# A change to a kernel

A Trainium2 kernel in raw Bass. Each change is traced through the code before it is run; then its result is given, and at the end why.

## The inputs

From the reference program:

~~~python
kernel_name = 'mk_macaron_d2_jaxref_r8_bc59e0'
~~~

The reference program's inputs, by name, type and shape:

~~~text
L0_attn_x: float32 [8, 256, 128]
L0_attn_w_in: float32 [8, 16, 16]
L0_attn_b_in: float32 [8, 16]
L0_attn_w_a: float32 [8, 16, 16]
L0_attn_b_a: float32 [8, 16]
L0_attn_a_param: float32 [128]
L0_ffn_Wr: float32 [8, 128]
L0_ffn_W1: float32 [8, 512, 128]
L0_ffn_b1: float32 [8, 512]
L0_ffn_W2: float32 [8, 128, 512]
L0_ffn_b2: float32 [8, 128]
L1_attn_Wqkv: float32 [128, 384]
L1_attn_bqkv: float32 [384]
L1_attn_Wproj: float32 [128, 128]
L1_attn_bproj: float32 [128]
L1_attn_w1: float32 [1, 32]
L1_attn_b1: float32 [32]
L1_attn_w2: float32 [32, 16]
L1_attn_b2: float32 [16]
L1_attn_c_param: float32 []
L1_attn_L_multiplier: float32 []
L1_ffn_Wqkv: float32 [6, 128, 3072]
L1_ffn_q_scale: float32 [6, 64]
L1_ffn_k_scale: float32 [6, 64]
L1_ffn_Wo: float32 [6, 1024, 128]
L1_ffn_ln_g: float32 [6, 128]
L1_ffn_ln_b: float32 [6, 128]
L1_ffn_W1: float32 [6, 128, 682]
L1_ffn_b1: float32 [6, 682]
L1_ffn_W2: float32 [6, 341, 128]
L1_ffn_b2: float32 [6, 128]
~~~

## The kernel

This version passes the check below. Parts that the changes do not touch are left out, as marked.

~~~python
import numpy as np
import concourse.bass as bass
from concourse import mybir
from contextlib import ExitStack
FP32 = mybir.dt.float32
BF16 = mybir.dt.bfloat16
FP32R = mybir.dt.float32r
ALU = mybir.AluOpType
ACT = mybir.ActivationFunctionType
AX = mybir.AxisListType
P = 128
B, T = 8, 256
# ... lines 13 to 16 left out
BIG = 1.0e30
# ... lines 18 to 21 left out
NH, HD, BW = 16, 8, 32
HV = HD + 2
INIT_L = 512.0
DEPTH, HEADS, DH, WIN = 6, 16, 64, 32
INNER = HEADS * DH
DI = int(P * 4 * 2 / 3)
HG = 4
# ... lines 29 to 40 left out
def layer_norm_block(nc, res, src, dst, add_shifted=None):
    bank, avg, eps = res["bank"], res["avg"], res["eps"]
    with ExitStack() as ctx:
# ... lines 44 to 56 left out
        with nc.Block() as block:
            @block.tensor
            def _(pe):
                for c in range(NC):
                    if add_shifted is not None:
# ... lines 62 to 69 left out
            def _(dve):
                if add_shifted is not None:
# ... lines 72 to 120 left out
def moe_phase(nc, res, d, M, XN):
    bank, ident = res["bank"], res["ident"]
    with ExitStack() as ctx:
# ... lines 124 to 151 left out
        up, act_d, down, weighed, added = sem("moe_up"), sem("moe_act"), sem("moe_down"), sem("moe_weighed"), sem("moe_added")
# ... lines 153 to 156 left out
        with nc.Block() as block:
# ... lines 158 to 176 left out
            def _(act):
                act.wait_ge(dch, 2)
                nc.scalar.activation(pr[:, :, :], lg[:, :, :], ACT.Exp).then_inc(lgd, 1)
                for q in range(TILES // 4):
                    act.wait_ge(combT_d, q + 1)
                    nc.scalar.activation(combT[:, q * CH:(q + 1) * CH], bank[1 + q][0:EXPERTS, :],
                                         ACT.Copy).then_inc(combT_e, 1)
            @block.vector
            def _(dve):
# ... lines 186 to 190 left out
                L = bank[0][:, 0:TE].rearrange("p (t e) -> p t e", e=EXPERTS)
# ... lines 192 to 220 left out
        with nc.Block() as block:
# ... lines 222 to 236 left out
            def _(pe):
# ... lines 238 to 245 left out
                def out(e, par, c, first):
# ... lines 247 to 252 left out
                    i.then_inc(down, 1)
# ... lines 254 to 267 left out
            def _(act):
                def gelus(e, par, c, first):
                    if not (first and c < 2 and par == 0):
                        act.wait_ge(down, idx(e, c) - 1)
                    if c == 0:
                        act.wait_ge(w_ld[par], (e - par) * 24 + 48)
                    for f in range(FB):
                        act.wait_ge(up, idx(e, c) * FB + (f + 1))
                        nc.scalar.activation(H[:, c % 2, f * CH:(f + 1) * CH], bank[f][:, :], ACT.Gelu,
                                             bias=bb[:, par, f:f + 1]).then_inc(act_d, 1)
                def pair(k, first):
                    for par in range(2):
                        for c in range(NC):
                            gelus(k * 2 + par, par, c, first)
# ... lines 282 to 285 left out
            def _(dve):
                def weigh(k, par, c, first):
                    e = k * 2 + par
                    if c == 0:
                        dve.wait_ge(cb_ld[par], k * 16 + 16)
                        dve.wait_ge(w_ld[par], k * 48 + 48)
                    dve.wait_ge(down, idx(e, c) + 1)
                    if not (first and par == 0 and c < 2):
                        dve.wait_ge(added, idx(e, c) - 1)
                    nc.vector.scalar_tensor_tensor(out=tmp[:, c % 2, :], in0=bank[4 + c % 2][:, :],
                                                   scalar=bb[:, par, FB:FB + 1], in1=cbc[:, par, c * CH:(c + 1) * CH],
                                                   op0=ALU.add, op1=ALU.mult).then_inc(weighed, 1)
                for par in range(2):
                    for c in range(NC):
                        weigh(0, par, c, True)
                with dve.Fori(1, EXPERTS // 2) as k:
                    for par in range(2):
                        for c in range(NC):
                            weigh(k, par, c, False)
# ... lines 305 to 321 left out
    bank = res["bank"]
# ... lines 323 to 430 left out
def local_transformer_phase(nc, res, d, X):
    bank, avg, eps, ident = res["bank"], res["avg"], res["eps"], res["ident"]
    A, TB, V_, PT_, F_, W_ = bank[0:2], bank[2], bank[2], bank[5], bank[6], bank[7]
# ... lines 434 to 437 left out
    with ExitStack() as ctx:
# ... lines 439 to 463 left out
        vv = sb("lt_vv", [P, 2, 2, HG * DH])
# ... lines 465 to 477 left out
        qkp, sqd, rotd, padd, ssd, qkd, tT, tE = [[sem(f"lt_{n}{t}") for t in range(2)] for n in (
            "qkp", "sqd", "rotd", "padd", "ssd", "qkd", "tT", "tE")]
        vmd, lnd, y0d, newt, rnd = [sem("lt_" + n) for n in ("vmd", "lnd", "y0d", "newt", "rnd")]
        simd, mskd, mxd, expd, rdd, pnd = [sem("lt_" + n) for n in ("simd", "mskd", "mxd", "expd", "rdd", "pnd")]
        ptT, ptE, pvd, oTe, wod, xup = [sem("lt_" + n) for n in ("ptT", "ptE", "pvd", "oTe", "wod", "xup")]
        vp, vE, vst, xcd, xsd = [sem("lt_" + n) for n in ("vp", "vE", "vst", "xcd", "xsd")]
# ... lines 484 to 486 left out
        fg, fgd, fa, fhd, fy, fx = [sem("lt_f" + n) for n in ("g", "gd", "a", "hd", "y", "x")]
# ... lines 488 to 499 left out
        def high_group(act, layer, j):
            act.wait_ge(wrld[j], layer * 16 + 16)
            nc.scalar.activation(wh[:, j * GROUPCOLS:(j + 1) * GROUPCOLS], wraw[:, j, :], ACT.Copy).then_inc(whigh, 1)
# ... lines 503 to 506 left out
        def high_up(act, layer):
# ... lines 508 to 510 left out
            nc.scalar.activation(w1h[:, :], w1[:, :], ACT.Copy).then_inc(w1high, 1)
# ... lines 512 to 514 left out
        with nc.Block() as block:
            @block.sync
            def _(sp):
# ... lines 518 to 522 left out
                sp.dma_start(d["v_scratch"][:, 0:WIN, :].rearrange("n p c -> p n c"),
                             vv[0:WIN, :, :, :].rearrange("p n t c -> p (n t) c")).then_inc(ist, 16)
# ... lines 525 to 548 left out
            def _(pool):
                nc.gpsimd.memset(vv[0:WIN, :, :, :], 0.0).then_inc(ipad, 1)
# ... lines 551 to 554 left out
        def unit(layer, s):
            while s < 0:
                layer, s = layer - 1, s + UL
            while s >= UL:
                layer, s = layer + 1, s - UL
            if isinstance(layer, int) and not 0 <= layer < DEPTH:
                return None
            return layer, s
        def back(u, k):
            return unit(u[0], u[1] - k)
        def ahead(u, k):
            return unit(u[0], u[1] + k) or (DEPTH - 1, UL - 1)
        def pair(layer, p):
            u = unit(layer, p * UP)
            return u and (u[0], u[1] // UP)
        def chunk(layer, s, after):
            return None if (s - after) % UP else pair(layer, (s - after) // UP)
        def next_layer(layer, s, after, j):
            u = unit(layer, s - after - j)
            return None if u is None or u[1] or (isinstance(layer, int) and layer == DEPTH) else u[0] + 1
        def upto(eng, s, u, n=1, per=1):
            if u is not None:
                eng.wait_ge(s, u[0] * (UL * per) + (u[1] * per + n))
        def upto_pair(eng, s, c, n=1, per=1):
            if c is not None:
                eng.wait_ge(s, c[0] * (NP * per) + (c[1] * per + n))
        def level(eng, u):
            if u is None or isinstance(u[0], int):
# ... lines 583 to 587 left out
        def stream(eng, slot, tail):
            for s in range(UL):
                slot(0, s)
            for layer in range(1, DEPTH):
                for s in range(UL):
                    slot(layer, s)
            for s in range(tail):
                slot(DEPTH, s)
# ... lines 596 to 601 left out
        with nc.Block() as block:
            @block.sync
            def _(sp):
                def spread(u):
                    k = u[1] % 4
                    upto(sp, vE, u)
                    rows = d["v_scratch"][k, WIN:WIN + T, :]
                    sp.dma_start(rows.rearrange("(t p) c -> p t c", t=2), vv[:, u[1] % 2, :, :]).then_inc(vst, 16)
                    upto(sp, vst, u, 16, 16)
                    for r in range(2):
                        windows = bass.AP(tensor=rows.tensor, offset=k * (WIN + T) * HG * DH + r * 2 * DH,
                                          ap=[[HG * DH, 2 * WIN], [WIN * HG * DH, 8], [1, 2 * DH]])
                        sp.dma_start(vw[64 * r:64 * r + 64, k, :, :], windows).then_inc(vld[k], 16)
                def reload(layer, s):
                    later = running(layer)
                    if s == 17:
                        for j in range(GJ):
                            sp.wait_ge(wlow, layer * GJ + (j + 1))
                            load_group(sp, layer + 1, j)
                    if later and 2 <= s < 2 + GJ:
                        upto(sp, wod, unit(layer, s - 2 - GJ))
                        load_output_group(sp, layer, s - 2)
                    if later and s == 6:
                        sp.wait_ge(w1low, layer)
                        load_columns(sp, w1, "lt_w1", layer, 0, w1ld)
                    if later and s == 8:
                        sp.wait_ge(fn2, layer * NP)
                        load_columns(sp, fva, "lt_fv", layer, 0, fvald)
# ... lines 630 to 636 stand in the diff
                        sp.wait_ge(fx, layer * (4 * NP))
                        load_columns(sp, fvo, "lt_fv", layer, 2, fvold)
# ... lines 639 to 650 stand in the diff
            def _(pe):
                def project(u, t):
                    j, half = u[1] % GJ, batch(u) % 2
                    x = xh[:, half, t, :], xl[:, half, t, :]
                    if j == 0:
                        pe.wait_ge(xsd, u[0] * B + (batch(u) + 1))
                    if u[1] < GJ:
                        pe.wait_ge(wlow, u[0] * GJ + (j + 1))
                    upto(pe, sqd[t], back(u, 1))
                    upto(pe, rotd[t], back(u, 1), 2, 2)
                    c = slice(j * GROUPCOLS, j * GROUPCOLS + 512)
                    exact_product(nc, A[t][:, :], x, (wh[:, c], wl[:, c])).then_inc(qkp[t], 1)
# ... lines 663 to 677 stand in the diff
                                            (xh[:, half, t, :], xl[:, half, t, :]), (wh[:, c], wl[:, c]))
                    ins.then_inc(vp, 1)
                def scores(u):
                    par = u[1] % 2
                    here, read, taken = level(pe, u), level(pe, back(u, 1)), level(pe, back(u, 3))
                    pe.wait_ge(xsd, 1)
                    pe.wait_ge(tE[0], here)
                    pe.wait_ge(tE[1], here)
                    if read is not None:
                        pe.wait_ge(mskd, read)
                    if taken is not None:
                        pe.wait_ge(oTe, taken)
# ... lines 690 to 699 left out
                def turn_weights(u):
                    pe.wait_ge(vld[u[1] % 4], u[0] * (UL * 8) + (u[1] // 4 * 32 + 32))
                    if u[1] % UP == 5:
                        upto_pair(pe, fgd, pair(u[0], (u[1] - 13) // UP), 2, 3)
                    upto(pe, pnd, u)
                    upto(pe, ptE, back(u, 1))
# ... lines 706 to 709 left out
                def weigh(u):
                    k = u[1] % 4
                    read, taken, turned = level(pe, ahead(u, 2)), level(pe, back(u, 1)), level(pe, u)
                    pe.wait_ge(xsd, 1)
                    pe.wait_ge(ptE, turned)
                    if taken is not None:
                        pe.wait_ge(oTe, taken)
                    if read is not None:
# ... lines 718 to 727 left out
                    ins.then_inc(pvd, 1)
                def merge(u):
# ... lines 730 to 733 left out
                    if j == 0 and unit(u[0], u[1] - 1):
# ... lines 735 to 739 left out
                def mean(c):
                    upto_pair(pe, fhd, pair(c[0], c[1] - 1), 2, 3)
                    pe.wait_ge(xup, c[0] * (2 * B) + (4 * c[1] + 4))
                    nc.tensor.matmul(two(F_[:, :]), avg[:, :], xs(c), start=True, stop=True).then_inc(fmean, 1)
                def variance(c):
                    upto_pair(pe, fhd, pair(c[0], c[1] - 1), 3, 3)
                    upto_pair(pe, fsq, c)
                    nc.tensor.matmul(F_[:, :], avg[:, :], sqf[:, :], start=True, stop=True).then_inc(fvar, 1)
                def gate(c, k):
                    o, n = DB[k]
                    upto_pair(pe, flo, c)
                    if k == 0:
                        upto_pair(pe, fx, pair(c[0], c[1] - 1), 4, 4)
                    elif k == 1:
                        upto(pe, ptE, unit(c[0], UP * c[1] + 12))
                    else:
                        upto_pair(pe, fgd, c, 1, 3)
# ... lines 757 to 759 left out
                    exact_product(nc, into[0:n, :], (w1h[:, DI + o:DI + o + n], w1l[:, DI + o:DI + o + n]),
                                  (rh[:, :], rl[:, :])).then_inc(fg, 1)
                def linear(c, k):
                    o, n = DB[k]
                    if k == 0:
                        upto_pair(pe, fgd, c, 3, 3)
                    elif k == 1:
                        upto_pair(pe, fhd, c, 1, 3)
                    else:
                        upto_pair(pe, fdev, pair(c[0], c[1] + 1), 1, 1)
                        if pair(c[0], c[1] + 1) is None:
                            upto_pair(pe, fhd, c, 2, 3)
                    exact_product(nc, F_[0:n, :], (w1h[:, o:o + n], w1l[:, o:o + n]), (rh[:, :], rl[:, :])).then_inc(fa, 1)
                def down(c):
                    upto_pair(pe, flog, pair(c[0], c[1] + 1), 1, 1)
                    if c[1] == 0:
                        pe.wait_ge(w2ld, c[0] * 16 + 16)
                    upto_pair(pe, fhd, c, 3, 3)
                    for k, (o, n) in enumerate(DB):
                        ins = nc.tensor.matmul(F_[:, :], w2[0:n, k * P:(k + 1) * P], hh[0:n, k, :], start=(k == 0), stop=(k == 2))
# ... lines 780 to 828 stand in the diff
                def square_of(u, t):
                    upto(act, qkp[t], u)
                    upto(act, ssd[t], back(u, 1))
                    nc.scalar.activation(sq[:, t, :], A[t][:, :], ACT.Square).then_inc(sqd[t], 1)
                def take_turned(u, t):
                    upto(act, tT[t], u)
                    upto(act, simd, back(u, 2))
                    nc.scalar.activation(qkT[:, u[1] % 2, :, WIN + t * P:WIN + (t + 1) * P],
                                         TB.rearrange("p (a n) -> p a n", a=4), ACT.Copy).then_inc(tE[t], 1)
                def first_guess(u):
                    par = u[1] % 2
                    upto(act, vmd, u)
                    nc.scalar.activation(y0[:, par, :], vm[:, par, :], ACT.Ln, scale=2.0 ** 20).then_inc(lnd, 1)
                    upto(act, lnd, u)
                    upto(act, rnd, back(u, 2))
                    nc.scalar.activation(y0[:, par, :], y0[:, par, :], ACT.Exp, scale=-0.5,
                                         bias=res["ln1024"][:, 0:1]).then_inc(y0d, 1)
                def exponentials(u, e):
                    par = u[1] % 2
                    upto(act, mxd, u)
                    upto(act, rdd, back(u, 2))
                    for c in range(4 * e, 4 * e + 4):
                        p = pb[:, u[1] % 4, c, :]
                        ins = nc.scalar.activation(p, p, ACT.Exp, bias=mx[:, par, c:c + 1], accum_out=sm[:, par, c:c + 1])
                    ins.then_inc(expd, 1)
                def take_weights(u):
                    upto(act, ptT, u)
# ... lines 856 to 861 stand in the diff
                    nc.scalar.activation(oT[:, u[1] % 2, :, :], O2, ACT.Copy).then_inc(oTe, 1)
                def square_deviation(c):
                    upto_pair(act, fdev, c)
                    nc.scalar.activation(sqf[:, :], dev[:, :], ACT.Square).then_inc(fsq, 1)
                def inverse_deviation(c):
                    upto_pair(act, fvar, c)
                    nc.scalar.activation(sqf[:, :], F_[:, :], ACT.Ln, bias=eps[:, 0:1]).then_inc(flog, 1)
                    upto_pair(act, flog, c)
                    upto_pair(act, flo, pair(c[0], c[1] - 1))
                    nc.scalar.activation(rs[:, :], sqf[:, :], ACT.Exp, scale=-0.5).then_inc(frs, 1)
                def high(c):
                    upto_pair(act, fn2, c)
                    upto_pair(act, fa, pair(c[0], c[1] - 1), 3, 3)
                    nc.scalar.activation(rh[:, :], rs[:, :], ACT.Copy).then_inc(fhi, 1)
                def gelus(c):
# ... lines 877 to 883 stand in the diff
                    nc.scalar.preload_act_table_set("natural_log_exp_and_others")
                def slot(L, s):
                    u0, u1, u2, u3, u5 = unit(L, s), unit(L, s - 1), unit(L, s - 2), unit(L, s - 3), unit(L, s - 5)
                    if s == 15 and running(L):
# ... lines 888 to 921 stand in the diff
                        high_group(act, next_layer(L, s, 30, 1), 1)
                    if next_layer(L, s, 30, 2) is not None:
                        high_group(act, next_layer(L, s, 30, 2), 2)
                    if next_layer(L, s, 30, 3) is not None:
                        high_group(act, next_layer(L, s, 30, 3), 3)
                nc.scalar.preload_act_table_set("natural_log_exp_and_others")
                stream(act, slot, 10)
            @block.vector
            def _(dve):
                def table(u, t, cs):
                    o = (2 * t + cs) * 2 * DH
# ... lines 933 to 935 left out
                def sine(u, t):
                    upto(dve, sqd[t], u)
                    upto(dve, padd[t], back(u, 1))
                    a4 = A[t][:, :].rearrange("p (w h u c) -> p w h u c", w=2, u=2, c=DH // 2)
                    o4 = t2[:, t, :].rearrange("p (w h u c) -> p w h u c", w=2, u=2, c=DH // 2)
                    s4 = table(u, t, 1).rearrange("p (w u c) -> p w u c", w=2, u=2).unsqueeze(2).to_broadcast([P, 2, HG, 2, DH // 2])
                    nc.vector.tensor_tensor(o4, a4[:, :, :, ::-1, :], s4, ALU.mult).then_inc(rotd[t], 1)
                def cosine(u, t):
                    upto(dve, sqd[t], u)
                    upto(dve, tT[t], back(u, 2))
                    c3 = table(u, t, 0).rearrange("p (w c) -> p w c", w=2).unsqueeze(2).to_broadcast([P, 2, HG, DH])
                    nc.vector.tensor_tensor(t1[:, u[1] % 2, t, :].rearrange("p (w h c) -> p w h c", w=2, c=DH),
                                            A[t][:, :].rearrange("p (w h c) -> p w h c", w=2, c=DH), c3, ALU.mult).then_inc(rotd[t], 1)
                def lengths(u, t):
                    upto(dve, sqd[t], u)
                    nc.vector.tensor_reduce(ss[:, u[1] % 2, 8 * t:8 * t + 8], sq[:, t, :].rearrange("p (h c) -> p h c", c=DH),
                                            AX.X, ALU.add).then_inc(ssd[t], 1)
                def floor(u):
                    upto(dve, ssd[0], u)
                    upto(dve, ssd[1], u)
                    upto(dve, rnd, back(u, 2))
                    nc.vector.tensor_tensor(vm[:, u[1] % 2, :], ss[:, u[1] % 2, :], res["tiny"][:, :], ALU.max).then_inc(vmd, 1)
                def mask_scores(u):
                    upto(dve, simd, u)
                    upto(dve, ptT, back(u, 4))
                    nc.vector.tensor_tensor(pb[:, u[1] % 4, :, :].rearrange("p (e g) k -> p e g k", e=2), S2,
                                            mask[:, :, :].unsqueeze(1).to_broadcast([P, 2, 4, 2 * WIN]), ALU.add).then_inc(mskd, 1)
                def maxima(u):
                    upto(dve, mskd, u)
                    upto(dve, expd, back(u, 2), 2, 2)
                    nc.vector.tensor_reduce(mx[:, u[1] % 2, :], pb[:, u[1] % 4, :, :], AX.X, ALU.max, negate=True).then_inc(mxd, 1)
                def inverse_sums(u):
# ... lines 968 to 978 stand in the diff
                        x = X[lo:lo + 64, batch(u) * XS + sh:batch(u) * XS + sh + T]
                        nc.vector.tensor_tensor(x, W_[lo:lo + 64, 0:T], x, ALU.add).then_inc(xup, 1)
                def deviation(c):
                    upto_pair(dve, fmean, c)
                    nc.vector.tensor_tensor(two(dev[:, :]), xs(c), two(F_[:, :]), ALU.subtract).then_inc(fdev, 1)
                def normalise(c):
                    upto_pair(dve, frs, c)
                    if c[1] == 0:
                        dve.wait_ge(fvald, c[0] * 16 + 16)
                    nc.vector.tensor_tensor(rs[:, :], dev[:, :], rs[:, :], ALU.mult).then_inc(fn1, 1)
                    upto_pair(dve, fn1, c)
                    nc.vector.tensor_scalar(rs[:, :], rs[:, :], fva[:, 0:1], fva[:, 1:2], ALU.mult, ALU.add).then_inc(fn2, 1)
                def product(c, k):
                    o, n = DB[k]
                    if c[1] == 0 and k == 0:
                        dve.wait_ge(fvlld, c[0] * 16 + 16)
                    upto_pair(dve, fa, c, k + 1, 3)
                    upto_pair(dve, fgd, c, k + 1, 3)
                    upto_pair(dve, fy, pair(c[0], c[1] - 1))
                    nc.vector.scalar_tensor_tensor(out=hh[0:n, k, :], in0=F_[0:n, :], scalar=fvl[0:n, k:k + 1],
                                                   in1=gl[0:n, k, :], op0=ALU.add, op1=ALU.mult).then_inc(fhd, 1)
                def update(c):
                    if c[1] == 0:
                        dve.wait_ge(fvold, c[0] * 16 + 16)
                    upto_pair(dve, fy, c)
                    for i in range(2):
                        for lo, sh in ((0, 0), (64, 1)):
                            b = 2 * c[1] + i
                            x = X[lo:lo + 64, b * XS + sh:b * XS + sh + T]
# ... lines 1008 to 1054 stand in the diff
            def _(pool):
                def split_batch(layer, b):
                    half = b % 2
                    x = X[:, b * XS:b * XS + T]
                    nc.gpsimd.tensor_copy(xh[:, half, :, :].rearrange("p t n -> p (t n)"), x).then_inc(xcd, 1)
                    nc.gpsimd.tensor_copy(xc[:, :], x).then_inc(xcd, 1)
                    pool.wait_ge(xcd, layer * (2 * B) + (2 * b + 2))
                    nc.gpsimd.tensor_tensor(xl[:, half, :, :].rearrange("p t n -> p (t n)"), xc[:, :],
                                            xh[:, half, :, :].rearrange("p t n -> p (t n)").bitcast(FP32),
                                            ALU.subtract).then_inc(xsd, 1)
                def next_batch(u):
                    if u[1] % GJ == 1:
                        n = unit(u[0], u[1] - 1 + GJ)
                        if n is None:
                            return
                        read, c = level(pool, back(u, 2)), pair(n[0] - 1, n[1] // UP)
                        ready = c and level_pair(pool, c)
                        pool.wait_ge(xsd, 1)
                        if read is not None:
                            pool.wait_ge(vp, read)
                        if ready is not None:
# ... lines 1076 to 1081 left out
                def newton(u):
                    par = u[1] % 2
                    upto(pool, y0d, u)
                    nc.gpsimd.tensor_tensor(ya[:, par, :], y0[:, par, :], y0[:, par, :], ALU.mult).then_inc(newt, 1)
                    upto(pool, newt, u, 1, 3)
                    nc.gpsimd.tensor_tensor(yb[:, par, :], ya[:, par, :], vm[:, par, :], ALU.mult).then_inc(newt, 1)
                    upto(pool, newt, u, 2, 3)
                    nc.gpsimd.tensor_tensor(ya[:, par, :], yb[:, par, :], res["three"][:, :], ALU.subtract).then_inc(newt, 1)
                    upto(pool, newt, u, 3, 3)
                    nc.gpsimd.tensor_tensor(rn[:, par, :], ya[:, par, :], y0[:, par, :], ALU.mult).then_inc(rnd, 1)
                def normalise_qk(u, t):
                    upto(pool, rnd, u)
                    upto(pool, padd[t], u)
                    o = t1[:, u[1] % 2, t, :].rearrange("p (h c) -> p h c", c=DH)
                    nc.gpsimd.tensor_tensor(o, o, rn[:, u[1] % 2, 8 * t:8 * t + 8].unsqueeze(2).to_broadcast([P, 8, DH]),
                                            ALU.mult).then_inc(qkd[t], 1)
                def normalise_weights(u):
                    upto(pool, rdd, u)
                    o = pb[:, u[1] % 4, :, :]
                    nc.gpsimd.tensor_tensor(o, o, rd[:, u[1] % 2, :].unsqueeze(2).to_broadcast([P, 8, 2 * WIN]),
                                            ALU.mult).then_inc(pnd, 1)
                def low(c):
                    upto_pair(pool, fhi, c)
# ... lines 1105 to 1129 stand in the diff
                        low_group(pool, next_layer(L, s, 30, 1), 1)
                    if next_layer(L, s, 30, 2) is not None:
                        low_group(pool, next_layer(L, s, 30, 2), 2)
                    if next_layer(L, s, 30, 3) is not None:
                        low_group(pool, next_layer(L, s, 30, 3), 3)
                split_batch(0, 0)
                stream(pool, slot, 9)
        clear(nc, sems)
def fire_attention_phase(nc, res, d, M, XN):
    bank, ident = res["bank"], res["ident"]
    C = 3 * P
    GA, GT = 12, 4
    RM = T + 4 * (T // 4 - 1)
    ROFF = RM - T
    with ExitStack() as ctx:
# ... lines 1145 to 1167 left out
        vv = sb("fa_vv", [P, 2, 2, NH, HV])
        S = sb("fa_S", [P, 4, 512])
# ... lines 1170 to 1178 left out
        with nc.Block() as block:
# ... lines 1180 to 1191 left out
            def _(pool):
                nc.gpsimd.memset(w2[:, :], 0.0).then_inc(zd, 1)
                nc.gpsimd.memset(vv[:, :, :, :, :], 1.0)
# ... lines 1195 to 1269 left out
        ptT, ptE, pvd = [sem("fa_" + n) for n in ("ptT", "ptE", "pvd")]
        xbd, projd, qE, kzd, vE = [sem("fa_" + n) for n in ("xbd", "projd", "qE", "kzd", "vE")]
# ... lines 1272 to 1274 left out
        def back(g, k):
            b, i = g
            i -= k
            while i < 0:
                b, i = b - 1, i + G2
            return None if isinstance(b, int) and b < 0 else (b, i)
        def upto(eng, s, q):
            if q is not None:
                eng.wait_ge(s, q[0] * G2 + (q[1] + 1))
# ... lines 1284 to 1286 left out
        def tile_end(q):
            if q is None or q[1] % GA not in (GT - 1, GA - 1):
# ... lines 1289 to 1294 left out
        def pipeline(eng, slot):
            for i in range(G2):
                slot((0, i), True)
            with eng.Fori(1, B // 2) as b:
                for i in range(G2):
                    slot((b, i), True)
            for i in range(YPR + 1):
                slot((B // 2, i), False)
        def at(g, k, live):
            q = back(g, k)
            return q if q is not None and (live or q[0] == B // 2 - 1 and isinstance(q[0], int)) else None
        with nc.Block() as block:
            @block.gpsimd
            def _(pool):
                def slot(g, live):
# ... lines 1310 to 1315 left out
                    if q is not None:
# ... lines 1317 to 1321 left out
                pipeline(pool, slot)
            @block.tensor
            def _(pe):
                def slot(g, live):
                    if live and g[1] % GA == 1:
                        par = g[1] // GA
                        pe.wait_ge(xbd, g[0] * 2 + (par + 1))
                        if par or not isinstance(g[0], int):
                            pe.wait_ge(kzd, (g[0] * 2 + par) * 4)
                            pe.wait_ge(vE, g[0] * 2 + par)
# ... lines 1332 to 1340 left out
                    if q is not None:
                        upto(pe, expd, q)
                        upto(pe, ptE, back(q, 2))
# ... lines 1344 to 1348 left out
                    if q is not None:
# ... lines 1350 to 1352 left out
                        upto(pe, addd, back(q, 2))
# ... lines 1354 to 1358 left out
                    if tl is not None:
# ... lines 1360 to 1363 left out
                    if tl is not None:
# ... lines 1365 to 1368 left out
                    if q is not None:
# ... lines 1370 to 1372 left out
                        if first:
                            tb = tile_end((q[0], q[1] - q[1] % GA + (GT - 1 if t == 0 else GA - 1)))
                            upto_tile(pe, ond, tb, 1)
                            pe.wait_ge(vE, q[0] * 2 + (par + 1))
                        for k in range(nh):
                            o = bank[4][:, (h0 + k) * HV:(h0 + k + 1) * HV]
                            for kt in range(t + 1):
                                ins = nc.tensor.matmul(o, pT[:, q[1] % 2, k * (t + 1) + kt, :], vv[:, par, kt, h0 + k, :],
                                                       start=(kt == 0), stop=(kt == t), skip_group_check=True)
                        ins.then_inc(pvd, 1)
                pipeline(pe, slot)
            @block.scalar
            def _(act):
                def slot(g, live):
# ... lines 1387 to 1392 left out
                    if q is not None:
                        upto(act, ptT, q)
                        upto(act, pvd, back(q, 2))
                        nc.scalar.activation(pT[:, q[1] % 2, :, :], bank[2 + q[1] % 2][:, :].rearrange("p (h q) -> p h q", h=4),
                                             ACT.Copy).then_inc(ptE, 1)
                    q = at(g, SIM, live)
                    if q is not None:
# ... lines 1400 to 1403 left out
                    if tl is not None:
                        upto_tile(act, oTd, tl)
                        nc.scalar.activation(oT[:, :], bank[5][:, 0:P], ACT.Copy).then_inc(oTe, 1)
                    tl = tile_end(at(g, YPR, live))
                    if tl is not None:
# ... lines 1409 to 1411 left out
                pipeline(act, slot)
            @block.vector
            def _(dve):
                def slot(g, live):
                    i, par = g[1] % GA, g[1] // GA
                    if live and i == 1:
                        dve.wait_ge(projd, g[0] * 4 + (2 * par + 2))
                        nc.vector.tensor_tensor(vv[:, par, :, :, 0:HD],
                                                bank[7][:, 0:T].rearrange("p (t h c) -> p t h c", t=2, h=NH),
                                                bv[:, :].rearrange("p (h c) -> p h c", h=NH).unsqueeze(1)
                                                .to_broadcast([P, 2, NH, HD]), ALU.add).then_inc(vE, 1)
# ... lines 1423 to 1432 left out
                    if q is not None:
# ... lines 1434 to 1436 left out
                        upto(dve, ptT, back(q, 4))
# ... lines 1438 to 1443 left out
                    if tl is not None:
                        o = bank[4][:, 0:NH * HV].rearrange("p (h c) -> p h c", h=NH)
                        upto(dve, pvd, q)
# ... lines 1447 to 1453 left out
                    if tl is not None:
# ... lines 1455 to 1457 left out
                pipeline(dve, slot)
# ... lines 1459 to 1463 left out
        ps = ctx.enter_context(nc.psum_tensor("ps", [P, 8, 512], FP32))
        bank = [ps[:, i, :] for i in range(8)]
# ... lines 1466 to 1533 left out
def mask_constants():
# ... lines 1535 to 1537 left out
    first, later = [np.where(m, 0.0, -BIG) for m in (own | prev & (q >= WIN), own | prev)]
    return np.concatenate([first, first, later, later], 1).astype(np.float32)
# ... lines 1540 to 1592 left out
~~~

## The check

Each version is built for the chip and then run in the instruction-level simulator with its race detector on. The run must end, and the outputs must be finite and agree with the reference within bounds. A version can fail by a data race, a semaphore race, a deadlock, NaN or inf, wrong values, a read of memory that it has not written, or a refusal by the build. The simulator fills memory that was never written with NaN and refuses most reads of bytes that still belong to an earlier tile. The race detector takes semaphore waits and drains, with what follows from them, as order. Queue order serves between TensorE's matmuls and transposes, except in the row-tile case below; on another engine it does not order a compute instruction's write after an earlier compute instruction's read, whatever the distance. It also counts as data races, when nothing orders them, two engines on one PSUM bank and 32-partition quadrant, reads included; two matmuls from different row tiles of one tiling mode into one bank and quadrant; and two Pool instructions in which different Q7 cores both read or both write the same 16 partitions, the cores being counted from each operand's start partition. A wait on an engine's compute instruction covers its earlier compute instructions. Most reads of SBUF or PSUM bytes last written under another tensor's name are refused, padding included.

## Change 1, to the kernel above

~~~diff
--- before.py
+++ after.py
@@ -630,7 +630,7 @@
                     if later and s == 10:
                         sp.wait_ge(fgd, layer * (3 * NP))
                         load_columns(sp, fvg, "lt_fv", layer, 6, fvgld)
-                    if later and s == 14:
+                    if later and s == 15:
                         sp.wait_ge(fhd, layer * (3 * NP))
                         load_columns(sp, fvl, "lt_fv", layer, 3, fvlld)
                     if later and s == 16:
@@ -639,12 +639,12 @@
                         sp.wait_ge(fy, layer * NP)
                         load_columns(sp, w2, "lt_w2", layer, 0, w2ld)
                 def slot(L, s):
-                    u2 = unit(L, s - 2)
+                    u1 = unit(L, s - 1)
                     if not isinstance(L, int) or L < DEPTH:
                         reload(L, s)
-                    if u2:
-                        spread(u2)
-                stream(sp, slot, 2)
+                    if u1:
+                        spread(u1)
+                stream(sp, slot, 1)
                 for j in range(GJ):
                     sp.wait_ge(wrld[j], 16 * (DEPTH + 1))
             @block.tensor
@@ -663,15 +663,19 @@
                 def turn(u, t):
                     upto(pe, qkd[t], u)
                     if t == 0:
-                        upto(pe, vE, back(u, 1))
+                        upto(pe, tE[1], back(u, 1))
+                        if unit(u[0], u[1] - 1) is None:
+                            upto(pe, vE, u)
                     else:
-                        upto(pe, tE[0], u)
+                        upto(pe, vE, ahead(u, 1))
+                        if unit(u[0], u[1] + 1) is None:
+                            upto(pe, tE[0], u)
                     for q in range(4):
                         ins = nc.tensor.transpose(TB[:, q * P:(q + 1) * P], t1[:, u[1] % 2, t, q * P:(q + 1) * P], ident[:, :])
                     ins.then_inc(tT[t], 1)
                 def values(u):
                     j, half = u[1] % GJ, batch(u) % 2
-                    upto(pe, tE[1], u)
+                    upto(pe, tE[0], back(u, 1))
                     c = slice(j * GROUPCOLS + 512, (j + 1) * GROUPCOLS)
                     for t in range(2):
                         ins = exact_product(nc, V_[:, t * HG * DH:(t + 1) * HG * DH],
@@ -780,49 +784,51 @@
                     ins.then_inc(fy, 1)
                 def slot(L, s):
                     u0, u1, u2, u5 = unit(L, s), unit(L, s - 1), unit(L, s - 2), unit(L, s - 5)
-                    c = chunk(L, s, 23)
-                    if c:
-                        down(c)
                     if u5:
                         turn_weights(u5)
+                    if u0:
+                        project(u0, 0)
+                    if u1:
+                        values(u1)
                     c = chunk(L, s, 18)
                     if c:
-                        linear(c, 0)
+                        linear(c, 1)
+                    if u5:
+                        weigh(u5)
+                    if u2:
+                        turn(u2, 1)
+                    c = chunk(L, s, 17)
+                    if c:
+                        gate(c, 0)
                     c = chunk(L, s, 13)
                     if c:
                         mean(c)
                     if u0:
-                        project(u0, 0)
                         project(u0, 1)
-                    c = chunk(L, s, 18)
-                    if c:
-                        linear(c, 1)
-                    if u2:
-                        turn(u2, 1)
-                    if u5:
-                        weigh(u5)
                     c = chunk(L, s, 17)
                     if c:
                         gate(c, 1)
-                    c = chunk(L, s, 17)
-                    if c:
-                        gate(c, 0)
-                    c = chunk(L, s, 21)
-                    if c:
-                        linear(c, 2)
                     c = chunk(L, s, 14)
                     if c:
                         variance(c)
-                    if u2:
-                        values(u2)
-                        scores(u2)
                     if u5:
                         merge(u5)
-                    c = chunk(L, s, 17)
-                    if c:
-                        gate(c, 2)
                     if u1:
                         turn(u1, 0)
+                    c = chunk(L, s, 17)
+                    if c:
+                        gate(c, 2)
+                    c = chunk(L, s, 21)
+                    if c:
+                        linear(c, 2)
+                    if u2:
+                        scores(u2)
+                    c = chunk(L, s, 17)
+                    if c:
+                        linear(c, 0)
+                    c = chunk(L, s, 23)
+                    if c:
+                        down(c)
                 stream(pe, slot, 16)
             @block.scalar
             def _(act):
@@ -856,6 +862,11 @@
                     upto(act, pvd, back(u, 2))
                     nc.scalar.activation(pT[:, u[1] % 2, :, :], PT_.rearrange("p (c q) -> p c q", c=4),
                                          ACT.Copy).then_inc(ptE, 1)
+                def take_values(u):
+                    upto(act, vp, u)
+                    upto(act, vst, back(u, 2), 16, 16)
+                    upto(act, pvd, back(u, 4))
+                    nc.scalar.activation(vv[:, u[1] % 2, :, :], V_.rearrange("p (t c) -> p t c", t=2), ACT.Copy).then_inc(vE, 1)
                 def take_output(u):
                     upto(act, pvd, u)
                     upto(act, wod, back(u, 2))
@@ -877,7 +888,7 @@
                     if c[1] == 0:
                         act.wait_ge(fvgld, c[0] * 16 + 16)
                     for k, (o, n) in enumerate(DB):
-                        upto_pair(act, fg, c, (2, 1, 3)[k], 3)
+                        upto_pair(act, fg, c, (1, 2, 3)[k], 3)
                         upto_pair(act, fhd, pair(c[0], c[1] - 1), k + 1, 3)
                         into = PT_ if k == 1 else F_
                         nc.scalar.activation(gl[0:n, k, :], into[0:n, :], ACT.Gelu, bias=fvg[0:n, k:k + 1]).then_inc(fgd, 1)
@@ -888,34 +899,36 @@
                         high_up(act, L)
                     if u5:
                         take_weights(u5)
+                    if u1:
+                        first_guess(u1)
                     c = chunk(L, s, 16)
                     if c:
                         high(c)
-                    c = chunk(L, s, 14)
-                    if c:
-                        square_deviation(c)
+                    if u1:
+                        take_values(u1)
                     if u0:
                         square_of(u0, 0)
-                    if u1:
-                        first_guess(u1)
+                    if u5:
+                        take_output(u5)
                     if u2:
                         take_turned(u2, 1)
+                    c = chunk(L, s, 13)
+                    if c:
+                        square_deviation(c)
+                    if u3:
+                        exponentials(u3, 0)
                     if u0:
                         square_of(u0, 1)
-                    if u5:
-                        take_output(u5)
+                    c = chunk(L, s, 17)
+                    if c:
+                        gelus(c)
                     c = chunk(L, s, 14)
                     if c:
                         inverse_deviation(c)
-                    if u3:
-                        exponentials(u3, 0)
-                    c = chunk(L, s, 17)
-                    if c:
-                        gelus(c)
+                    if u1:
+                        take_turned(u1, 0)
                     if u3:
                         exponentials(u3, 1)
-                    if u1:
-                        take_turned(u1, 0)
                     if next_layer(L, s, 30, 0) is not None:
                         high_group(act, next_layer(L, s, 30, 0), 0)
                     if next_layer(L, s, 30, 1) is not None:
@@ -968,11 +981,6 @@
                     upto(dve, expd, u, 2, 2)
                     upto(dve, pnd, back(u, 2))
                     nc.vector.reciprocal(rd[:, u[1] % 2, :], sm[:, u[1] % 2, :]).then_inc(rdd, 1)
-                def take_values(u):
-                    upto(dve, vp, u)
-                    upto(dve, vst, back(u, 2), 16, 16)
-                    upto(dve, pvd, back(u, 4))
-                    nc.vector.tensor_copy(vv[:, u[1] % 2, :, :], V_.rearrange("p (t c) -> p t c", t=2)).then_inc(vE, 1)
                 def update_x(u):
                     upto(dve, wod, u)
                     for lo, sh in ((0, 0), (64, 1)):
@@ -1008,47 +1016,44 @@
                             nc.vector.scalar_tensor_tensor(out=x, in0=F_[lo:lo + 64, i * T:(i + 1) * T], scalar=fvo[lo:lo + 64, 0:1],
                                                            in1=x, op0=ALU.add, op1=ALU.add).then_inc(fx, 1)
                 def slot(L, s):
-                    u0, u1, u2, u3, u4, u5 = unit(L, s), unit(L, s - 1), unit(L, s - 2), unit(L, s - 3), unit(L, s - 4), unit(L, s - 5)
-                    c = chunk(L, s, 18)
-                    if c:
-                        product(c, 0)
-                    if u1:
-                        lengths(u1, 0)
-                    c = chunk(L, s, 13)
-                    if c:
-                        deviation(c)
-                    c = chunk(L, s, 15)
-                    if c:
-                        normalise(c)
-                    if u1:
-                        lengths(u1, 1)
-                    if u4:
-                        inverse_sums(u4)
-                    if u1:
-                        floor(u1)
-                    c = chunk(L, s, 20)
-                    if c:
-                        product(c, 1)
+                    u0, u2, u3, u5 = unit(L, s), unit(L, s - 2), unit(L, s - 3), unit(L, s - 5)
                     if u3:
                         maxima(u3)
-                    c = chunk(L, s, 23)
-                    if c:
-                        update(c)
+                    c = chunk(L, s, 22)
+                    if c:
+                        product(c, 2)
+                    if u0:
+                        lengths(u0, 0)
+                        sine(u0, 0)
+                    c = chunk(L, s, 13)
+                    if c:
+                        deviation(c)
                     if u0:
                         cosine(u0, 0)
-                        sine(u0, 0)
+                    c = chunk(L, s, 20)
+                    if c:
+                        product(c, 1)
+                    if u0:
+                        lengths(u0, 1)
+                        cosine(u0, 1)
+                    c = chunk(L, s, 15)
+                    if c:
+                        normalise(c)
                     if u2:
-                        take_values(u2)
+                        mask_scores(u2)
+                    c = chunk(L, s, 17)
+                    if c:
+                        product(c, 0)
                     if u0:
-                        cosine(u0, 1)
+                        floor(u0)
                         sine(u0, 1)
-                    c = chunk(L, s, 21)
-                    if c:
-                        product(c, 2)
+                    c = chunk(L, s, 23)
+                    if c:
+                        update(c)
+                    if u3:
+                        inverse_sums(u3)
                     if u5 and u5[1] % GJ == GJ - 1:
                         update_x(u5)
-                    if u2:
-                        mask_scores(u2)
                 dve.wait_ge(fvlld, 16)
                 stream(dve, slot, 16)
             @block.gpsimd
@@ -1105,25 +1110,24 @@
                     upto_pair(pool, fa, pair(c[0], c[1] - 1), 3, 3)
                     nc.gpsimd.tensor_tensor(rl[:, :], rs[:, :], rh[:, :].bitcast(FP32), ALU.subtract).then_inc(flo, 1)
                 def slot(L, s):
-                    u0, u1, u2, u4 = unit(L, s), unit(L, s - 1), unit(L, s - 2), unit(L, s - 4)
+                    u0, u1, u4 = unit(L, s), unit(L, s - 1), unit(L, s - 4)
                     if s == 15 and running(L):
                         low_up(pool, L)
-                    if u2:
-                        normalise_qk(u2, 1)
                     if u0:
                         next_batch(u0)
                     if u1:
+                        newton(u1)
+                        normalise_qk(u1, 0)
                         add_turned(u1, 1)
                     if u4:
                         normalise_weights(u4)
-                    c = chunk(L, s, 16)
-                    if c:
-                        low(c)
-                    if u1:
-                        newton(u1)
-                        normalise_qk(u1, 0)
                     if u0:
                         add_turned(u0, 0)
+                    if u1:
+                        normalise_qk(u1, 1)
+                    c = chunk(L, s, 16)
+                    if c:
+                        low(c)
                     if next_layer(L, s, 30, 0) is not None:
                         low_group(pool, next_layer(L, s, 30, 0), 0)
                     if next_layer(L, s, 30, 1) is not None:
~~~

### Trace

1. Hunks.
- SP: the `fvl` reload moves from s 14 to 15; `spread` runs on u1, tail 1.
- PE waits: `turn` and `values` get new waits over bank 2 (`TB`, `V_`).
- PE slot: reordered; `values` moves to u1, `linear(c,0)` to after-17, `down` goes last.
- ACT: gains `take_values` (`vp`, `vst`, `pvd`, `vE`, `vv`); the `gelus` fg counts become 1,2,3; `square_deviation` moves to after-13; slot reordered.
- DVE: loses `take_values`; `lengths` and `floor` move to u0, `inverse_sums` to u3, products to 17/20/22; `sine` precedes `cosine` for t=0.
- Pool: `normalise_qk(.,1)` moves to u1; slot reordered.

2. Sizes: GJ is 4 (16 heads, HG 4), so UL = 32. The tails and `4*c[1]+4` fit UP = 8, NP = 4.

3. Bank 2. Does each write follow the last read? The PE order in slot s is `values(s-1)`, `turn(s-2,1)`, `turn(s-1,0)`.
- `values(u)` overwrites `turn(u-1,0)` and waits `tE[0], back(u, 1)`.
- `turn(u,1)` overwrites `values(u+1)` and waits `vE, ahead(u, 1)`.
- `turn(u,0)` overwrites `turn(u-1,1)` and waits `tE[1], back(u, 1)`.
- First trip: `values((0,0))` has no predecessor; `turn((0,0),0)` adds `vE, u`; `turn((0,0),1)` waits vE 2.
- Middle, u=(2,10), i.e. number 74: `values` waits tE[0] ≥ 74, which is unit 73's.
- Last, (5,31): `ahead` gives the unit itself, and the extra `tE[0], u` (192) covers `turn(.,0)`.

ACT now makes every read of this bank.

4. Deadlock around bank 2, slot s. `take_values(s-1)` waits `pvd, back(u, 4)`, unit s-5, whose `weigh` is in the same PE slot. Before `weigh(u5)`, PE needs `ptE(u5)` (`take_weights` is earlier on ACT), oTe of s-6, `rotd[0]` and `sqd[0]` of s-1, and tE[0] of s-2, all earlier. The read level concerns unit s-3, whose `mask_scores` ran in slot s-1; the semaphore's line is left out. PE reaches `weigh` before `turn(u2,1)` needs vE(s-1). No cycle.

5. Moved `take_values`. `vv[u%2]` is reused after `vst` of u-2. `spread` waits `vE`; ACT has already waited pvd(u-4), so rewriting `v_scratch[k]` and `vw[k]` follows `weigh(u-4)`, and `turn_weights(u-4)` had waited its `vld` total. A PSUM source and SBUF destination are legal on ScalarE. SP's tail of 1 reaches (5,31).

6. `wh` group j is overwritten by `high_group`, whose printed wait is only `wrld[j]`. Is the last PE reader ordered? That is `values(28+j)` in PE slot 29+j. `high_group` comes in ACT slot 30+j after `take_turned(u1,0)`, whose `tT[0]` wait covers earlier PE work. Ordered.

7. Input batches. At u=4b+1, Pool waits vp for 4b-1, issued in PE slot 4b. This protects the half being overwritten and is available before Pool needs it.

8. A[t], t1, t2. `project` waits sqd and both rotd counts of u-1. `sine` waits `padd` of u-1 for t2; `cosine` waits `tT` of u-2 for t1[par]. Swapping them for t=0 leaves two increments per unit. `add_turned`'s waits are left out, so a partial rotd count there cannot be inspected; `project` asks for 2. `sine(u0,1)` needs padd[1](u1): Pool reaches it after `newton(u1)`, fed by `first_guess(u1)` from the previous slot's `floor`. Progress holds.

9. Pool same-queue WAR: `newton(u)` rewrites `rn[par]`, read by both `normalise_qk(u-2,.)`. DVE's `cosine(u,0)` and `cosine(u,1)` wait tT(u-2), hence qkd, and both precede `floor(u)`; vmd leads to y0d, which `newton` waits. `floor` also waits rnd(u-2), closing ya, yb and vm. `normalise_qk(u1,1)` now follows `add_turned(u1,1)` with its `padd[1]` wait.

10. Attention. `scores(u2)` needs tE[1](u2) and oTe(u5), both produced on ACT after its PE inputs earlier in the slot. `mask_scores` then serves `maxima` in the next slot. `inverse_sums(u3)` waits expd(u3), the last attention work of ACT's slot; it precedes only `update_x`, and nothing ACT needs there waits on it. Its pnd(u-2) concerns s-5, done in Pool slot s-1.

11. Bank 6, chunk c: gate 0, gate 2, linear 0, linear 1, mean(c+1), linear 2, variance(c+1), down.
- Gate 0 waits fx of c-1 and flo(c); gate 2 waits fgd 1; linear 0 waits fgd 3; linear 1 waits fhd 1.
- mean(c+1) waits fhd 2, linear 2 waits fdev(c+1), variance(c+1) waits fhd 3, down waits flog(c+1).

Each wait names the preceding reader. PE issues gates 0,1,2, matching fg 1,2,3.

12. Same-slot cycles. After-17: gates, gelus, linear 0, product 0. The gates' printed waits need only flo, fx, ptE and fgd. `product(c,0)` follows `mask_scores(u2)`, whose `scores` precedes linear 0 on PE. After-21: mean(c+1) precedes linear 2, and `deviation` is earlier on DVE. After-22: product 2 comes second on DVE and needs linear 2 from the prior slot, so variance can proceed. After-23: down precedes update.

13. Bank 5. Gate 1 in slot 8c+17 waits ptE of unit 8c+12. The next `turn_weights`, unit 8c+13, waits fgd 2, and the second gelu is k=1.

14. `sqf` and `dev`. Can the earlier `square_deviation(c)` overwrite sqf under the old Exp? It waits fdev(c); DVE had waited frs(c-1) in `normalise(c-1)`. `dev` itself is rewritten after the fn1 wait. Closed.

15. Reloads. The last product 2 falls in slot 14 of the next layer; SP waits fhd at 15 and the first product 0 is at 17. fva (8), fvg (10) and w1h (15) follow their last uses in slots 7, 9 and 13. Part of the w1 waits is left out, but flo follows `low_up` on Pool for every gate 0. Tails: down and update at 15, gelus at 9, low at 8; the ranges 16, 10 and 9 include them.

16. No fault is found. The riskiest new access is the interleaved use of bank 2, closed by `upto(pe, vE, ahead(u, 1))` with its companions in `turn` and `values`. The remaining doubt lies in the omitted waits. The forecast is a pass.

Verdict before the run: it passes the check (chance of passing: 85 in 100).

### Result

The version passed the check. It also gave the right result on a Trainium2 chip.

## Why change 1 passed

A near version failed with a data race:

~~~text
PsumBankConflict: PSUM bank conflict (core 0): PE WRITE(ps) and the earlier Activation READ(ps) both use PSUM bank 2, partitions 0-31, and nothing orders them: the earlier instruction is Activation instruction #347 and engine PE is only synchronized with Activation instructions through #346.
Prior Instruction I-26775 : ACT Activation wait:S[lt_vp_8]>=1 out=[dt.float32@lt_vv_8_set:[[1024, 128], [1, 512]]] in=[dt.float32@ps_set+1024:[[4096, 128], [1, 512]], 0, 1, 0] func=ActivationFunctionType.Copy  update:S[lt_vE_8]++1
[cut]
~~~

From that version to this one:

~~~diff
--- before.py
+++ after.py
@@ -665,4 +665,6 @@
                     if t == 0:
                         upto(pe, tE[1], back(u, 1))
+                        if unit(u[0], u[1] - 1) is None:
+                            upto(pe, vE, u)
                     else:
                         upto(pe, vE, ahead(u, 1))
~~~

The easiest place to break was bank 2 at the first unit. In slot 1 PE issues `values(u1)` and later `turn(u1, 0)`, both for (0,0). Between them ScalarE reads `V_` in `take_values`, which waits `vp` 1 and increments `vE`.

In the middle of the stream two waits cover that read. `turn(u-1, 1)` waits `vE` through `ahead(u, 1)`, and `turn(u, 0)` waits `tE[1]` of u-1, which ScalarE increments after `take_values(u)`. For (0,0) neither exists: `back(u, 1)` is None, so `upto` emits nothing. The line that orders the pair is `upto(pe, vE, u)` under `if unit(u[0], u[1] - 1) is None:`.

The near version lacks only those two lines. Its message names the ScalarE Copy into `lt_vv_8` that waits `lt_vp_8` at 1 and updates `lt_vE_8`, which is the first `take_values`. The PE write is likely the first transpose of `turn((0,0), 0)`; the message prints no PE instruction.

The deciding rule is in the message: PE write and Activation read use one bank and partitions with no order. The Trainium skill's PSUM page agrees, calling a TensorE write against a ScalarE read in one bank and quadrant a hardware error. The near version on a chip: not run.

The trace in hindsight. The forecast was right. Step 3 decided it: it ran (0,0) by hand and recorded that "`turn((0,0),0)` adds `vE, u`", the very wait missing from the near version. Recounted: number 74 waits `tE[0]` at 74, and the last unit gives 192.

Step 16 put the weight on `ahead(u, 1)` and named the first-unit guard only as a companion. Steps 4, 8 and 15 touched left-out lines (the `mask_scores` level, `add_turned`, part of the `w1` waits). The pass settles those doubts for the checker, and the correct chip result agrees with it.

To carry over. When a PSUM reader moves to another engine and the writer's waits refer to the previous or next unit, list the reader and next writer of the bank for the first and last units too: at the first, `back` gives None and the steady-state wait vanishes; at the last, `ahead` gives only the unit itself.
